# A change to a kernel

A Trainium2 kernel in raw Bass for eight cores. Each change is traced through the code before it is run; then its result is given, and at the end why.

## The inputs

From the reference program:

~~~python
kernel_name = 'mk_prb_d1_jaxref_1024_598236'
def setup_inputs(seed: int = 0):
    np.random.seed(seed)
    _w = jnp.asarray
    def _L0_attn_setup():
        import jax, jax.numpy as jnp
        import numpy as np
        D = 1024
        key = jax.random.key(seed)
        ks = jax.random.split(key, 7)
        s = D ** (-0.5)
        return {'x': jax.random.normal(ks[0], (8, 2048, D), dtype=jnp.float32), 'Wq': jax.random.normal(ks[1], (D, D), dtype=jnp.float32) * s, 'bq': jax.random.normal(ks[2], (D,), dtype=jnp.float32) * 0.01, 'Wk': jax.random.normal(ks[3], (D, D), dtype=jnp.float32) * s, 'bk': jax.random.normal(ks[4], (D,), dtype=jnp.float32) * 0.01, 'Wv': jax.random.normal(ks[5], (D, D), dtype=jnp.float32) * s, 'bv': jax.random.normal(ks[6], (D,), dtype=jnp.float32) * 0.01}
    _L0_attn_in = _L0_attn_setup()
    def _L0_ffn_setup():
        import jax, jax.numpy as jnp
        import numpy as np
        B, S, H, E = (2, 8192, 1024, 8)
        SCALE = 0.5
        key = jax.random.key(seed)
        k1, k2 = jax.random.split(key)
        x = jax.random.normal(k1, (B, S, H), dtype=jnp.float32)
        gate_w = jax.random.normal(k2, (E, H), dtype=jnp.float32) * 0.02
        coeff = SCALE * (1.0 + 0.05 * jnp.arange(E, dtype=jnp.float32))
        expert_w = coeff[:, None, None] * jnp.eye(H, dtype=jnp.float32)
        return {'x': x, 'gate_w': gate_w, 'expert_w': expert_w}
    _L0_ffn_in = _L0_ffn_setup()
    _d = {
        "L0_attn_x": _L0_attn_in["x"],
        "L0_attn_Wq": _L0_attn_in["Wq"],
        "L0_attn_bq": _L0_attn_in["bq"],
        "L0_attn_Wk": _L0_attn_in["Wk"],
        "L0_attn_bk": _L0_attn_in["bk"],
        "L0_attn_Wv": _L0_attn_in["Wv"],
        "L0_attn_bv": _L0_attn_in["bv"],
        "L0_ffn_gate_w": _L0_ffn_in["gate_w"],
        "L0_ffn_expert_w": _L0_ffn_in["expert_w"],
    }
    _x0 = _d["L0_attn_x"]
    _d["L0_attn_x"] = jax.random.normal(jax.random.fold_in(jax.random.key(seed), 1), (8, 4096, 1024), dtype=_x0.dtype)
    del _x0
    return _d
~~~

## The kernel

This version passes the check below. Parts that the changes do not touch are left out, as marked.

~~~python
import contextlib
import numpy as np
import ml_dtypes
import concourse.bass as bass
import concourse.mybir as mybir
from concourse.bass_utils import run_bass_kernel_spmd
F32 = mybir.dt.float32
BF16 = mybir.dt.bfloat16
U32 = mybir.dt.uint32
U8 = mybir.dt.uint8
Act = mybir.ActivationFunctionType
Alu = mybir.AluOpType
AX = mybir.AxisListType.X
S = 4096
D = 1024
E = 8
NT = S // 128
NB = S // 256
NP = 16 * NB
LEAD = 20
NX = 39
C0 = 104
R0 = 90
ROUTE_AT = {R0 + s: k for k, s in enumerate((0, 2, 3, 4, 5, 6, 7, 9))}
PRE = 8
G0 = -LEAD
def half(n):
    return 2 * C0 + 1 + 29 * n // 4
def units_before(c):
    if c <= 0:
        return PRE + max(0, c - G0) * 5 // 8
    return min(4 * NT, units_before(0) + c * 5 // 4)
def early(i):
    return i % 2 == 0 and 12 <= i
T_AT = {half(n): n for n in range(NX)}
H0_AT = {half(n) + 2: n for n in range(NX)}
H1_AT = {half(n) + 4: n for n in range(NX)}
BASE_AT = {c + 1: u // 4 for c in range(G0, NP)
           for u in range(units_before(c), units_before(c + 1)) if u % 4 == 3}
BASE_AT[-LEAD] = 1
LAST = max(NP, half(NX - 1) // 2 + 6)
GROUPS = [(i,) for i in range(4)] + [(i, i + 1) for i in range(4, NT, 2)]
STAT_AFTER = {2: 5, 3: 6, 4: 7}
STAT_AFTER.update({i: i // 2 + 5 for i in range(6, NT - 6, 2)})
def sub_step(b, k):
    return 16 * b + (-3, -2, -1)[k] if k < 3 else 16 * b + 2 * k - 5
SUB_AT = {sub_step(b, k): 8 * b + k for b in range(NB) for k in range(8)}
def build_nc():
    nc = bass.Bass("TRN2", target_bir_lowering=False, dynamic_dma_scratch_size=4096)
    def ext(name, shape, dt=F32):
        return nc.dram_tensor(name, shape, dt, kind="ExternalInput").ap()
    x_h = ext("x", [S, D])
    wq_h = ext("wq", [D, D])
    wk_h = ext("wk", [D, D])
    wv_h = ext("wvT", [D, D])
    ew_h = ext("ewp", [E * 256, 4096])
    gw_h = ext("gwb", [128, E * D])
    bqc_h = ext("bqc", [128, 8])
    bkc_h = ext("bkc", [128, 8])
    bvb_h = ext("bvb", [128, D])
    idm_h = ext("idm", [128, 128])
    idmb_h = ext("idmb", [128, 128], BF16)
    rc_h = ext("rc", [128, 288])
    tri_h = ext("tri", [128, 256], BF16)
    zb_h = ext("zb", [128, D], BF16)
    zf_h = ext("zf", [128, D])
    out_h = nc.dram_tensor("out", [S + 128, D], F32, kind="ExternalOutput").ap()
    s_Q = nc.dram_tensor("s_Q", [NB, 128, 2048], BF16, kind="Internal").ap()
    s_xnb = nc.dram_tensor("s_xnb", [S + 128, D], BF16, kind="Internal").ap()
    s_W = nc.dram_tensor("s_W", [E * 256, 4096], BF16, kind="Internal").ap()
    base = 4224
    RB = base + 131072
    def at(name, shape, dt, off):
        return nc.alloc_sbuf_tensor_at(name, shape, dt, offset=off)
    V = at("V", [128, NT * D], BF16, base)
    xnT = at("xnT", [128, NT * D], BF16, base + 65536)
    ring = at("ring", [128, LEAD * 512], F32, RB)
    Qb = at("Qb", [128, 2 * 2048], BF16, RB + 40960)
    run = at("run", [128, 512], F32, RB + 49152)
    acc = at("acc", [128, 512], F32, RB + 51200)
    stag = at("stag", [128, 2 * D], F32, RB + 53248)
    ZB = RB + 61440
    Wv = at("Wv", [128, 8 * D], BF16, RB)
    Wq = at("Wq", [128, 8 * D], BF16, RB + 16384)
    Wk = at("Wk", [128, 8 * D], BF16, RB + 32768)
    Mt = at("Mt", [128, 8 * D], BF16, RB)
    Qst = at("Qst", [128, 2 * 4096], BF16, RB + 16384)
    xin = at("xin", [128, 6 * D], F32, RB + 49152)
    xnb = at("xnb", [128, 4 * D], BF16, RB + 73728)
    bvb = at("bvb_s", [128, D], F32, ZB + 20480)
    gx = at("gx", [128, D], F32, ZB + 24576)
    g0x = at("g0x", [128, D], F32, RB + 43008)
    px1 = at("px1", [128, 3 * D], F32, RB + 49152)
    G1 = at("G1", [128, 3 * D], F32, ZB)
    G2 = at("G2", [128, 4 * D], F32, ZB + 12288)
    px = at("px", [128, 3 * D], F32, ZB)
    rc = at("rc_s", [128, 288], F32, ZB)
    tri = at("tri_s", [128, 256], BF16, ZB + 1152)
    mxr = at("mxr", [128, 32], F32, ZB + 1664)
    keyr = at("keyr", [128, 256], F32, ZB + 1792)
    kmr = at("kmr", [128, 32], F32, ZB + 2816)
# ... lines 102 to 120 left out
    SB = ZB + 28672
# ... lines 122 to 143 left out
    dump = at("dump", [128, D], U8, SB + 2912)
    V3 = V[:].rearrange("p (t f) -> p t f", t=NT)
    xnT4 = xnT[:].rearrange("p (t c s) -> p t c s", t=NT, c=8)
    Qb4 = Qb[:].rearrange("p (a c q) -> p a c q", a=2, c=8)
    ringP = ring[:].bitcast(BF16)
    EPS, ZERO, ONE = cst[:, 0:1], cst[:, 1:2], cst[:, 2:3]
# ... lines 150 to 152 left out
    def slot(j):
        o = 512 * (j % LEAD)
        return ring[:, o:o + 512]
    def ptile(c, t, q):
        o = 1024 * (c % LEAD) + 256 * t + 128 * q
        return ringP[:, o:o + 128]
    with contextlib.ExitStack() as es:
        def sem(name):
            return es.enter_context(nc.semaphore(name))
        pO = [es.enter_context(nc.psum_tensor(f"pO{q}", [128, D], F32)) for q in range(2)]
        pS = es.enter_context(nc.psum_tensor("pS", [128, D], F32))
        pM = es.enter_context(nc.psum_tensor("pM", [128, 512], F32))
        pE = es.enter_context(nc.psum_tensor("pE", [128, 512], F32))
# ... lines 166 to 179 left out
        a_xnb = sem("a_xnb")
        st_xnb = [sem(f"st_xnb{p}") for p in range(4)]
        t_tp = sem("t_tp")
        v_xnT = sem("v_xnT")
        a_xnT = sem("a_xnT")
        t_V = sem("t_V")
        v_V = sem("v_V")
        t_u = sem("t_u")
        a_u = sem("a_u")
# ... lines 189 to 197 left out
        a_Q = sem("a_Q")
        st_Q = [sem(f"st_Q{p}") for p in range(2)]
        ld_g1 = sem("ld_g1")
        ld_px = [sem(f"ld_px{p}") for p in range(3)]
        v_pd = sem("v_pd")
        ld_g2 = sem("ld_g2")
        ld_g7 = sem("ld_g7")
        v_g2 = sem("v_g2")
# ... lines 206 to 248 left out
        def _(sy):
            def load_x(i):
                p = i % 6
                sy.dma_start(xin[:, p * D:(p + 1) * D],
                             x_h[i * 128:(i + 1) * 128, :]).then_inc(ld_x[p], 16)
            def g_row(e):
                return gw_h[:, e * D:(e + 1) * D]
            load_x(0)
            sy.dma_start(identb[:], idmb_h).then_inc(ld_id, 16)
# ... lines 258 to 267 left out
            def x_used(i):
                sy.wait_ge(a_xnb, i + 1)
                if early(i):
                    sy.wait_ge(v_x, (i - 12) // 2 + 1)
            def store_xn(i):
                p = i % 4
                sy.dma_start(s_xnb[i * 128:(i + 1) * 128, :],
                             xnb[:, p * D:(p + 1) * D]).then_inc(st_xnb[p], 16)
            for i in range(NT - 6):
                x_used(i)
                load_x(i + 6)
# ... lines 279 to 282 left out
            def load_px(i):
                p = (i + 2) % 3
                if i >= 3:
                    sy.wait_ge(v_pd, i - 2)
                sy.dma_start(px1[:, p * D:(p + 1) * D],
                             x_h[i * 128:(i + 1) * 128, :]).then_inc(ld_px[p], 16)
# ... lines 289 to 292 left out
            for k, e in ((2, 0), (0, 2), (1, 3)):
                sy.dma_start(G1[:, k * D:(k + 1) * D], g_row(e)).then_inc(ld_g1, 16)
            x_used(30)
            load_px(1)
            store_xn(30)
            x_used(31)
            store_xn(31)
            for i in range(2, NT):
                load_px(i)
            sy.dma_start(s_xnb[S:S + 128, :], zb_h).then_inc(ld_z, 16)
            sy.dma_start(out_h[S:S + 128, :], zf_h).then_inc(ld_z, 16)
            def load_rx(i):
                p = i % 3
                if i >= 3:
                    sy.wait_ge(st_base[p], 16 * (i // 3))
                sy.dma_start(px[:, p * D:(p + 1) * D],
                             x_h[i * 128:(i + 1) * 128, :]).then_inc(ld_rx[p], 16)
            sy.wait_ge(v_pd, NT)
            sy.dma_start(G2[:, 3 * D:4 * D], g_row(7)).then_inc(ld_g7, 16)
            load_rx(0)
            load_rx(1)
            sy.wait_ge(v_g2, 1)
            load_rx(2)
            for i in range(NT):
                p = i % 3
                sy.wait_ge(a_base, i + 1)
                sy.dma_start(out_h[i * 128:(i + 1) * 128, :],
                             px[:, p * D:(p + 1) * D]).then_inc(st_base[p], 16)
                if i + 3 < NT:
                    load_rx(i + 3)
            for p in range(3):
                sy.wait_ge(st_base[p], 16 * ((NT + 2 - p) // 3))
            sy.dma_start(rc[:], rc_h).then_inc(ld_rc, 16)
            sy.dma_start(tri[:], tri_h).then_inc(ld_rc, 16)
# ... lines 327 to 339 left out
        def _(g):
            def load_wqk(n):
                wt, wh = (Wq, wq_h) if n < 8 else (Wk, wk_h)
                k = n % 8
                g.dma_start(wt[:, k * D:(k + 1) * D],
                            wh[k * 128:(k + 1) * 128, :]).then_inc(ld_wqk, 16)
            g.wait_ge(ld_x[0], 16)
            for k in range(8):
                g.dma_start(Wv[:, k * D:(k + 1) * D],
                            wv_h[k * 128:(k + 1) * 128, :]).then_inc(ld_wv[k], 16)
            for k, ts in enumerate(GROUPS):
                if k < 4:
                    continue
# ... lines 353 to 364 left out
            def cast_w(n):
                r = slice(64 * n, 64 * n + 64)
                g.dma_start(s_W[r, :].rearrange("r (k f) -> (r k) f", f=D),
                            ew_h[r, :].rearrange("r (k f) -> (r k) f", f=D)
                            ).then_inc(cw, 16)
# ... lines 370 to 377 left out
                        g.wait_ge(t_l, G // 8)
                    g.tensor_tensor(acc[:], P0, P1, op=Alu.add).then_inc(p_sum, 1)
                else:
                    g.wait_ge(p_sum, G)
                    g.tensor_tensor(acc[:], acc[:], P0, op=Alu.add).then_inc(p_add, 1)
                    adds += 1
                    g.wait_ge(p_add, adds)
                    g.tensor_tensor(acc[:], acc[:], P1, op=Alu.add).then_inc(p_sum, 1)
                if G % 8 == 7:
                    g.wait_ge(p_sum, G + 1)
                    g.tensor_tensor(acc[:, 0:256], acc[:, 0:256], acc[:, 256:512],
                                    op=Alu.add).then_inc(p_fold, 1)
            added = 0
            scattered = 0
            def all_scattered():
                if scattered >= 1:
                    g.wait_ge(st_y[0], 16 * ((scattered + 1) // 2))
                if scattered >= 2:
                    g.wait_ge(st_y[1], 16 * (scattered // 2))
            def add_out(b, q):
                i = 2 * b + q
                g.wait_ge(a_O, i + 1)
                g.wait_ge(st_base[i % 3], 16 * (i // 3 + 1))
                g.dma_start(out_h[i * 128:(i + 1) * 128, :], stag[:, q * D:(q + 1) * D],
                            accum_op=Alu.add).then_inc(st_out, 16)
            def gather_w(n, h):
                if n >= 1:
                    g.wait_ge(t_H, 2 * (n - 1) + h + 1)
                g.indirect_dma_start(
                    We[:, h * 4096:(h + 1) * 4096], None,
                    s_W, bass.IndirectOffsetOnAxis(widx[:, 2 * n + h:2 * n + h + 1], 0)
                ).then_inc(ld_w[h], 16)
            def gather_x(n):
                if n >= 1:
                    g.wait_ge(t_xT, n)
                g.indirect_dma_start(
                    xg[:], None, s_xnb, bass.IndirectOffsetOnAxis(perm[:, n:n + 1], 0)
                ).then_inc(ld_xg, 16)
            def scatter_y(n):
                g.wait_ge(a_y, 2 * n + 2)
                g.wait_ge(st_out, 16 * added)
                all_scattered()
                g.indirect_dma_start(
                    out_h, bass.IndirectOffsetOnAxis(perm[:, n:n + 1], 0),
                    ye[:, (n % 2) * D:(n % 2 + 1) * D], None,
                    compute_op=Alu.add).then_inc(st_y[n % 2], 16)
            pending = []
            for c in range(-LEAD, LAST + 1):
                G = (c + 3) // 2
                if c % 2 == 1 and 0 <= G < 8 * NB and G % 8 > 1:
                    psum(G)
                if c % 16 == 15 and 0 <= (c + 1) // 2 < 8 * NB:
                    psum((c + 1) // 2)
                if c % 16 == 0 and 0 <= c < NP:
                    psum(c // 2 + 1)
                n = (c + 18) // 3
                if c % 3 == 0 and 0 <= n < 32:
                    cast_w(n)
                if c == R0 + 10:
                    g.wait_ge(v_perm, 1)
                    for p in range(4):
                        g.wait_ge(st_xnb[p], 16 * 8)
                    g.wait_ge(ld_z, 32)
                    gather_x(0)
                    g.wait_ge(v_perm, 2)
                    g.wait_ge(cw, 16 * 32)
                    gather_w(0, 0)
                    gather_w(0, 1)
                    for p in range(3):
                        g.wait_ge(st_base[p], 16 * ((NT + 2 - p) // 3))
                if c % 16 == 0 and 16 <= c < NP:
                    pending.append(c // 16 - 1)
                due = pending and not C0 <= c <= half(NX - 1) // 2
                for h in (2 * c - 1, 2 * c):
                    if h in T_AT and T_AT[h] + 1 < NX:
                        gather_x(T_AT[h] + 1)
                    if h in H0_AT and H0_AT[h] + 1 < NX:
                        gather_w(H0_AT[h] + 1, 0)
                        due = pending
                    if h in H1_AT and H1_AT[h] + 1 < NX:
                        gather_w(H1_AT[h] + 1, 1)
                if due:
                    b = pending.pop()
                    all_scattered()
                    add_out(b, 0)
                    add_out(b, 1)
                    added += 2
                for h in (2 * c - 2, 2 * c - 1):
                    if h in H1_AT:
                        scatter_y(H1_AT[h])
                        scattered += 1
            g.wait_ge(st_out, 32 * (NB - 1))
            g.wait_ge(st_y[0], 16 * 20)
            g.wait_ge(st_y[1], 16 * 19)
        @blk.vector
        def _(v):
            v.memset(cst[:, 0:1], 1e-5)
            v.memset(cst[:, 1:2], 0.0).then_inc(v_cst, 1)
            v.memset(ONE, 1.0)
            v.memset(logit[:], 0.0)
            def stat(k):
                ts = GROUPS[k]
                for i in ts:
                    p = i % 6
                    v.wait_ge(ld_x[p], 16 * (i // 6 + 1))
                    if i >= 4:
                        v.drain()
                    for h in range(2):
                        o = (i % 4) * 12 + 6 * h
                        v.bn_stats(st6[:, o:o + 6],
                                   xin[:, p * D + h * 512:p * D + (h + 1) * 512])
                v.drain()
                for i in ts:
                    o = (i % 4) * 12
                    v.bn_aggr(mv[:, 2 * i:2 * i + 2], st6[:, o:o + 12])
                v.drain()
                a, b = ts[0], ts[-1] + 1
                mvk = mv[:, 2 * a:2 * b].rearrange("p (i m) -> p i m", m=2)
                v.tensor_scalar(nmean[:, a:b], mvk[:, :, 0], -1.0, None,
                                op0=Alu.mult).then_inc(v_stat, 1)
            def unit(xt, row, i, out):
                v.drain()
                v.scalar_tensor_tensor(dump[:], xt, nmean[:, i:i + 1], row,
                                       op0=Alu.add, op1=Alu.mult, accum_out=out)
            def pass1(i):
                p = (i + 2) % 3
                v.wait_ge(ld_px[p], 16 * (i // 3 + 1))
                xt = px1[:, p * D:(p + 1) * D]
                if not early(i):
                    unit(xt, gx[:], i, logit[:, 8 * i + 1:8 * i + 2])
                unit(xt, G1[:, 0:D], i, logit[:, 8 * i + 2:8 * i + 3])
                unit(xt, G1[:, D:2 * D], i, logit[:, 8 * i + 3:8 * i + 4])
                v.drain()
                v.sem_inc(v_pd, 1)
            for k in range(4):
                stat(k)
            for i in range(4):
                v.wait_ge(t_tp, i + 1)
                v.tensor_copy(xnT[:, i * D:(i + 1) * D], (pMb, pEb)[i % 2][:]
                              ).then_inc(v_xnT, 1)
            stat(4)
            v.wait_ge(ld_bv, 16)
            pV = [pO[0], pO[1], pS]
            for i in range(NT):
                v.wait_ge(t_V, i + 1)
                v.tensor_tensor(V[:, i * D:(i + 1) * D], pV[i % 3][:], bvb[:],
                                op=Alu.add).then_inc(v_V, 1)
                if i in STAT_AFTER:
                    stat(STAT_AFTER[i])
                if i == 7:
                    v.wait_ge(ld_gx, 32)
                    v.tensor_tensor(gx[:], gx[:], g0x[:], op=Alu.subtract).then_inc(v_gx, 1)
                if i == 8:
                    v.wait_ge(ld_c, 48)
                    v.tensor_copy(bqb, bqc[:])
                    v.tensor_copy(bkb, bkc[:]).then_inc(v_pre, 1)
                if i % 2 == 1 and i + 5 < NT and early(i + 5):
                    p = (i + 5) % 6
                    unit(xin[:, p * D:(p + 1) * D], gx[:], i + 5,
                         logit[:, 8 * i + 41:8 * i + 42])
                    v.drain()
                    v.sem_inc(v_x, 1)
                if i == 29:
                    v.wait_ge(ld_g1, 48)
                    for k in range(2):
                        v.tensor_tensor(G1[:, k * D:(k + 1) * D], G1[:, k * D:(k + 1) * D],
                                        G1[:, 2 * D:3 * D], op=Alu.subtract)
                if i == 30:
                    pass1(0)
            for i in range(1, NT):
                pass1(i)
            v.wait_ge(a_cq, 1)
            v.wait_ge(ld_g2, 48)
            for k in range(4):
                if k == 3:
                    v.wait_ge(ld_g7, 16)
                op = v.tensor_tensor(G2[:, k * D:(k + 1) * D], G2[:, k * D:(k + 1) * D],
                                     G1[:, 2 * D:3 * D], op=Alu.subtract)
            op.then_inc(v_g2, 1)
            def unit2(u):
                i, r = divmod(u, 4)
                p = i % 3
                if r == 0:
                    v.wait_ge(ld_rx[p], 16 * (i // 3 + 1))
                unit(px[:, p * D:(p + 1) * D], G2[:, r * D:(r + 1) * D], i,
                     logit[:, 8 * i + 4 + r:8 * i + 5 + r])
                if r == 3:
                    v.drain()
                    v.sem_inc(v_rd, 1)
            for u in range(PRE):
                unit2(u)
            def runmax(j):
                k = j % 16
                b = j // 16
                v.wait_ge(a_S, j + 1)
                ps = pS[:, (j % 2) * 512:(j % 2 + 1) * 512]
                if k == 0:
                    if b >= 1:
                        v.wait_ge(t_mT, b)
                    v.tensor_copy(run[:], ps).then_inc(v_max, 1)
                else:
                    v.drain()
                    v.tensor_tensor(run[:], run[:], ps, op=Alu.max).then_inc(v_max, 1)
                if k == 15:
                    v.drain()
                    v.tensor_tensor(run[:, 0:256], run[:, 0:256], run[:, 256:512],
                                    op=Alu.max).then_inc(v_fold, 1)
            def rowmax(b):
                v.wait_ge(t_mT, b + 1)
                v.tensor_reduce(mx[:], pM[:, 0:256].rearrange("p (q k) -> p q k", q=2),
                                axis=AX, op=Alu.max)
                v.drain()
                v.tensor_tensor(mx[:], mx[:], cq[:, 2 * b:2 * b + 2], op=Alu.add)
                v.drain()
                v.tensor_tensor(mx[:], mx[:], cq[:, 2 * b:2 * b + 2],
                                op=Alu.subtract).then_inc(v_mx, 1)
            def sub(G):
                if G % 8 == 0:
                    v.wait_ge(t_mB, G // 8 + 1)
                o = 512 * ((2 * G) % LEAD)
                s4 = ring[:, o:o + 1024].rearrange("p (t q) -> p t q", t=4)
                v.tensor_tensor(s4, s4, pM[:, 256:512].unsqueeze(1).to_broadcast([128, 4, 256]),
                                op=Alu.subtract).then_inc(v_sub, 1)
            L3 = logit[:].rearrange("p (i e) -> p i e", e=8)
            key3 = keyr[:].rearrange("p (i e) -> p i e", e=8)
            oh_ie = ohr[:].rearrange("p (e i) -> p i e", e=8)
            oh_ei = ohr[:].rearrange("p (e i) -> p e i", e=8)
            cnt3 = cpr[:, 0:256].rearrange("p (e i) -> p e i", e=8)
# ... lines 606 to 615 left out
            def mid(ap, n):
                return ap.unsqueeze(1).to_broadcast([128, n, ap.shape[1]])
            def last(ap, n):
                return ap.unsqueeze(2).to_broadcast([128, ap.shape[1], n])
            def route(k):
                v.drain()
# ... lines 622 to 633 left out
                if k == 1:
# ... lines 635 to 640 left out
                    v.drain()
                    v.tensor_tensor(exr[:], Fr[:], cpr[:, 0:256], op=Alu.subtract)
                    v.tensor_tensor(cm3, last(N8, 32), mid(J128, 8), op=Alu.is_gt)
                    v.drain()
# ... lines 645 to 647 left out
                    v.drain()
                    v.tensor_tensor(B8, BI8, TT8, op=Alu.subtract)
                if k == 2:
                    v.scalar_tensor_tensor(
                        B8, B8, 128.0, exr[:].rearrange("p (e i) -> p e i", e=8)[:, :, 0],
                        op0=Alu.mult, op1=Alu.subtract)
                    v.tensor_tensor(ofr[:], exr[:], cpr[:, 256:512], op=Alu.add)
                    v.drain()
# ... lines 656 to 704 left out
            for c in range(-LEAD, LAST + 1):
# ... lines 706 to 717 left out
                for u in range(units_before(c), units_before(c + 1)):
                    unit2(u)
                if c in ROUTE_AT:
                    route(ROUTE_AT[c])
            v.drain()
            v.wait_ge(ld_fin, 32)
            for q in range(2):
                v.wait_ge(t_last, q + 1)
                v.scalar_tensor_tensor(fin[:, q * D:(q + 1) * D], pO[q][:], linv[:, q:q + 1],
                                       fin[:, q * D:(q + 1) * D], op0=Alu.mult,
                                       op1=Alu.add).then_inc(v_fin, 1)
        @blk.scalar
        def _(a):
            a.wait_ge(v_cst, 1)
            a.activation(lnv[:, 0:1], EPS, Act.Ln, bias=EPS, scale=1.0)
            def small(k):
                b, e = GROUPS[k][0], GROUPS[k][-1] + 1
                a.wait_ge(v_stat, k + 1)
                mvk = mv[:, 2 * b:2 * e].rearrange("p (i m) -> p i m", m=2)
                a.drain()
                a.activation(lnv[:, 0:e - b], mvk[:, :, 1], Act.Ln, bias=EPS, scale=1.0)
                a.drain()
                a.activation(rstd[:, b:e], lnv[:, 0:e - b], Act.Exp, bias=ZERO,
                             scale=-0.5).then_inc(a_rstd, 1)
            def norm(i):
                if i < 4:
                    a.drain()
                    a.activation(nmr[:, i:i + 1], nmean[:, i:i + 1], Act.Copy, bias=0.0,
                                 scale=rstd[:, i:i + 1])
                    a.drain()
                elif i % 2 == 0:
                    a.wait_ge(p_nmr, i // 2 - 1)
                if i >= 4:
                    a.wait_ge(t_tp, i - 3)
                    a.wait_ge(st_xnb[i % 4], 16 * (i // 4))
                a.activation(xnb[:, (i % 4) * D:(i % 4 + 1) * D],
                             xin[:, (i % 6) * D:(i % 6 + 1) * D], Act.Identity,
                             bias=nmr[:, i:i + 1], scale=rstd[:, i:i + 1]
                             ).then_inc(a_xnb, 1)
            tpb = [pMb, pEb]
            def keep(i):
                a.wait_ge(t_tp, i + 1)
                a.copy(xnT[:, i * D:(i + 1) * D], tpb[i % 2][:]).then_inc(a_xnT, 1)
            for i in range(4):
                small(i)
                norm(i)
            small(4)
            norm(4)
            norm(5)
            keep(4)
            keep(5)
            small(5)
            norm(6)
            norm(7)
            for i in range(6, NT):
                keep(i)
                if i % 2 == 0 and i + 2 < NT:
                    small(i // 2 + 3)
                if i + 2 < NT:
                    norm(i + 2)
            a.wait_ge(t_u, 1)
            a.copy(ub[:], pM[:, 48:56]).then_inc(a_u, 1)
            pX = [pO[0], pO[1], pS]
            a.wait_ge(v_V, NT)
            for p in range(4):
                a.wait_ge(st_xnb[p], 16 * 8)
            for k in range(3):
                a.dma_start(G2[:, k * D:(k + 1) * D],
                            gw_h[:, (4 + k) * D:(5 + k) * D]).then_inc(ld_g2, 16)
            for c in range(8):
                a.wait_ge(t_M, c + 1)
                a.copy(Mt[:, c * D:(c + 1) * D], pX[c % 3][:]).then_inc(a_M, 1)
            bank = [pO[0][:, 0:512], pO[0][:, 512:D], pO[1][:, 0:512], pO[1][:, 512:D],
                    pS[:, 0:512], pS[:, 512:D]]
            a.wait_ge(p_rs1, 1)
            def base(i):
                a.wait_ge(v_rd, i + 1)
                xp = px[:, (i % 3) * D:(i % 3 + 1) * D]
                a.activation(xp, xp, Act.Identity, bias=nmr[:, i:i + 1],
                             scale=rs1[:, i:i + 1]).then_inc(a_base, 1)
            a.wait_ge(t_vb, 1)
            a.copy(vb[:], pM[:, 0:9]).then_inc(a_vb, 1)
            a.wait_ge(a_vb, 1)
            a.activation(cq[:], pM[:, 16:48], Act.Identity, bias=vb[:, 8:9],
                         scale=1.0).then_inc(a_cq, 1)
            for k in range(64):
                gq, j = divmod(k, 8)
                a.wait_ge(t_Q, k + 1)
                if gq == 0:
                    dst = Qb4[:, :, j, :]
                else:
                    if gq >= 3 and j == 0:
                        a.wait_ge(st_Q[gq % 2], 32 * ((gq - 1) // 2))
                    dst = Qst[:].rearrange("p (g a c q) -> p g a c q", g=2, a=2, c=8)[
                        :, gq % 2, :, j, :]
                a.activation(dst, bank[k % 6].rearrange("p (a q) -> p a q", a=2),
                             Act.Identity, bias=vb[:, j:j + 1], scale=1.0).then_inc(a_Q, 1)
                if j == 7 and gq >= 1:
                    a.wait_ge(a_Q, k + 1)
                    for h in range(2):
                        a.dma_start(s_Q[2 * gq + h],
                                    Qst[:, (gq % 2) * 4096 + h * 2048:
                                        (gq % 2) * 4096 + (h + 1) * 2048]
                                    ).then_inc(st_Q[gq % 2], 16)
            base(0)
            def evict_x(n):
                a.wait_ge(t_xT, n + 1)
                if n >= 1:
                    a.wait_ge(t_H, 2 * n)
                a.copy(xgT[:], pEb[:]).then_inc(a_xT, 1)
            def evict_y(n, h):
                a.wait_ge(t_H, 2 * n + h + 1)
                if n >= 2 and h == 0:
                    a.wait_ge(st_y[n % 2], 16 * (n // 2))
                o = (n % 2) * D + h * 512
                a.copy(ye[:, o:o + 512], pE[:]).then_inc(a_y, 1)
            def evict_job(h):
                if h in T_AT:
                    evict_x(T_AT[h])
                if h in H0_AT:
                    evict_y(H0_AT[h], 0)
                if h in H1_AT:
                    evict_y(H1_AT[h], 1)
            for c in range(-LEAD, LAST + 1):
                if c % 16 == 15 and 0 <= c < NP - 1:
                    b = c // 16
                    a.wait_ge(v_l, b + 1)
                    a.wait_ge(t_PV, c + 1)
                    if b >= 1:
                        a.wait_ge(st_out, 32 * b)
                    for q in range(2):
                        a.activation(stag[:, q * D:(q + 1) * D], pO[q][:], Act.Copy,
                                     bias=0.0, scale=linv[:, q:q + 1]).then_inc(a_O, 1)
                evict_job(2 * c)
                j = c + LEAD
                if j < NP:
                    a.wait_ge(t_S, j + 1)
                    if c >= 0:
                        a.wait_ge(p_sum, c // 2 + 1)
                    if j == 8:
                        a.wait_ge(st_Q[1], 32 * 4)
                        a.wait_ge(st_Q[0], 32 * 3)
                    a.copy(slot(j), pS[:, (j % 2) * 512:(j % 2 + 1) * 512]).then_inc(a_S, 1)
                    if j % 16 == 15 and j // 16 + 2 < NB:
                        b = j // 16 + 2
                        a.dma_start(Qb[:, (b % 2) * 2048:(b % 2 + 1) * 2048],
                                    s_Q[b]).then_inc(ld_Qb[b % 2], 16)
                if c - 1 in SUB_AT:
                    G = SUB_AT[c - 1]
                    a.wait_ge(v_sub, G + 1)
                    o = 512 * ((2 * G) % LEAD)
                    src = ring[:, o:o + 1024].rearrange("p (a s) -> p a s", a=2)
                    dst = ringP[:, 2 * o:2 * o + 2048].rearrange(
                        "p (a s) -> p a s", a=2)[:, :, 0:512]
                    a.activation(dst, src, Act.Exp, bias=ZERO,
                                 scale=1.0 / 32.0).then_inc(a_P, 1)
# ... lines 874 to 877 left out
        def _(t):
            t.wait_ge(ld_id, 16)
            tpb = [pMb, pEb]
            def turn(i):
                t.wait_ge(a_xnb, i + 1)
                if i >= 6:
                    t.wait_ge(a_xnT, i - 5)
                elif i >= 2:
                    t.wait_ge(v_xnT, i - 1)
                for dc in range(8):
                    tr = t.transpose(tpb[i % 2][:, dc * 128:(dc + 1) * 128],
                                     xnb[:, (i % 4) * D + dc * 128:
                                         (i % 4) * D + (dc + 1) * 128], identb[:])
                tr.then_inc(t_tp, 1)
            pX = [pO[0], pO[1], pS]
            def vmm(i, dc):
                for h in range(2):
                    mm = t.matmul(pX[i % 3][:, h * 512:(h + 1) * 512], xnT4[:, i, dc, :],
                                  Wv[:, dc * D + h * 512:dc * D + (h + 1) * 512],
                                  start=(dc == 0), stop=(dc == 7))
                return mm
            for i in range(3):
                turn(i)
            t.wait_ge(v_xnT, 3)
            for dc in range(8):
# ... lines 903 to 905 left out
                for i in range(3):
                    mm = vmm(i, dc)
                    if dc == 7:
                        mm.then_inc(t_V, 1)
            for i in range(3, NT):
                if 3 < i < NT - 1:
                    turn(i + 1)
                t.wait_ge(v_xnT, 4) if i == 3 else t.wait_ge(a_xnT, i - 3)
                t.wait_ge(v_V, i - 2)
                for dc in range(8):
                    mm = vmm(i, dc)
# ... lines 917 to 927 left out
            for c in range(8):
                if c < 3:
                    t.wait_ge(v_V, (NT - 1, NT, NT - 2)[c])
                else:
                    t.wait_ge(a_M, c - 2)
# ... lines 933 to 944 left out
            for ec in range(8):
                t.matmul(pM[:, 8:9], bkb[:, ec:ec + 1].to_broadcast([128, 128]),
                         bqb[:, ec:ec + 1], start=(ec == 0), stop=(ec == 7))
            for i in range(NT):
                for dc in range(8):
                    mm = t.matmul(pM[:, 16 + i:17 + i], xnT4[:, i, dc, :], ub[:, dc:dc + 1],
# ... lines 951 to 978 left out
            def pv(c):
# ... lines 980 to 984 left out
                if c == NP - 1:
                    for q in range(2):
# ... lines 987 to 992 left out
                        mm.then_inc(t_last, 1)
                    return
                for kt in range(2):
                    for q in range(2):
# ... lines 997 to 1000 left out
                                          V3[:, 2 * k + kt, h * 512:(h + 1) * 512],
                                          start=(k + kt == 0), stop=(k == 15 and kt == 1))
                mm.then_inc(t_PV, 1)
            def turn_xg(n):
                t.wait_ge(ld_xg, 16 * (n + 1))
                t.wait_ge(a_y, 2 * n) if n else t.wait_ge(v_perm, 1)
                for dc in range(8):
                    tr = t.transpose(pEb[:, dc * 128:(dc + 1) * 128],
                                     xg[:, dc * 128:(dc + 1) * 128], identb[:])
                tr.then_inc(t_xT, 1)
            def expert(n, h):
                t.wait_ge(ld_w[h], 16 * (n + 1))
                t.wait_ge(a_xT, n + 1) if h == 0 else t.wait_ge(a_y, 2 * n + 1)
                for dc in range(8):
                    mm = t.matmul(pE[:], xgT[:, dc * 128:(dc + 1) * 128],
                                  We[:, h * 4096 + dc * 512:h * 4096 + (dc + 1) * 512],
                                  start=(dc == 0), stop=(dc == 7))
                mm.then_inc(t_H, 1)
            def job(h):
                if h in T_AT:
                    turn_xg(T_AT[h])
                if h in H0_AT:
                    expert(H0_AT[h], 0)
                if h in H1_AT:
                    expert(H1_AT[h], 1)
            for c in range(-LEAD, LAST + 1):
                if 0 <= c < NP:
                    pv(c)
                job(2 * c)
                if c + LEAD < NP:
                    scores(c + LEAD)
                b = (c + 4) // 16
                if (c + 4) % 16 == 0 and 0 <= b < NB:
                    t.wait_ge(v_fold, b + 1)
                    if b == 0:
                        t.wait_ge(a_cq, 1)
                    else:
                        t.wait_ge(v_sub, 8 * b)
                    if b >= 2:
                        t.wait_ge(v_l, b - 1)
                    for q in range(2):
                        tr = t.transpose(pM[:, q * 128:(q + 1) * 128],
                                         run[:, q * 128:(q + 1) * 128], ident[:])
                    tr.then_inc(t_mT, 1)
                b = (c + 3) // 16
                if (c + 3) % 16 == 0 and 0 <= b < NB:
                    t.wait_ge(v_mx, b + 1)
                if (c + 3) % 16 == 0 and b >= 1:
                    t.wait_ge(p_fold, b)
                    for q in range(2):
                        lm = t.matmul(pM[:, q:q + 1], acc[:, q * 128:(q + 1) * 128],
                                      ONE, start=True, stop=True)
                    lm.then_inc(t_l, 1)
                if (c + 3) % 16 == 0 and 0 <= b < NB:
                    for q in range(2):
                        tr = t.transpose(pM[:, 256 + q * 128:256 + (q + 1) * 128],
                                         mx[:, q:q + 1].to_broadcast([128, 128]), ident[:])
                    tr.then_inc(t_mB, 1)
                if c == R0 + 1:
                    t.wait_ge(v_oh, 1)
                    t.matmul(pE[:, 0:256], tri[:, 128:256], ohr[:], start=True, stop=True)
                    t.matmul(pE[:, 256:512], tri[:, 0:128], ohr[:],
                             start=True, stop=True).then_inc(t_cnt, 1)
                if c == R0 + 8:
                    t.wait_ge(v_inv, 2)
                    for i in range(NT):
                        mm = t.matmul(pE[:, 0:78], Ar[:, i * 128:(i + 1) * 128],
                                      Bvr[:, i * 78:(i + 1) * 78],
                                      start=(i == 0), stop=(i == NT - 1))
                    mm.then_inc(t_inv, 1)
                job(2 * c + 1)
    return nc
def _host_inputs(inputs):
    f32 = np.float32
    bf = ml_dtypes.bfloat16
    def arr(n):
        return np.asarray(inputs[n], f32)
    ew = arr("L0_ffn_expert_w")
    p = np.arange(128, dtype=f32)
    rc = np.zeros((128, 288), f32)
    rc[:, 0:8] = 8 - np.arange(8)
    rc[:, 8:40] = 128 * np.arange(32)
    rc[:, 40:79] = 128 * np.arange(1, 40)
    rc[:, 79:118] = np.arange(39)
    rc[:, 118:150] = np.arange(1, 33)
    rc[:, 150:278] = np.arange(128)
    rc[:, 278] = p
    rc[:, 279] = S + 128 + p
    rc[:, 280] = 2 * p
    tri = np.zeros((128, 256), f32)
    tri[:, 0:128] = p[:, None] < p[None, :]
    tri[:, 128:256] = 1.0
    ewp = ew.reshape(E, 2, 512, 8, 128).transpose(0, 4, 1, 3, 2).reshape(E * 256, 4096)
    return {
        "wq": np.ascontiguousarray(arr("L0_attn_Wq")),
        "wk": np.ascontiguousarray(arr("L0_attn_Wk")),
        "wvT": np.ascontiguousarray(arr("L0_attn_Wv").T),
        "ewp": np.ascontiguousarray(ewp),
        "gwb": np.ascontiguousarray(np.broadcast_to(
            arr("L0_ffn_gate_w").reshape(1, E * D), (128, E * D))),
        "bqc": np.ascontiguousarray(arr("L0_attn_bq").reshape(8, 128).T),
        "bkc": np.ascontiguousarray(arr("L0_attn_bk").reshape(8, 128).T),
        "bvb": np.ascontiguousarray(np.broadcast_to(arr("L0_attn_bv"), (128, D))),
        "idm": np.eye(128, dtype=f32),
        "idmb": np.eye(128, dtype=bf),
        "rc": rc,
        "tri": tri.astype(bf),
        "zb": np.zeros((128, D), bf),
        "zf": np.zeros((128, D), f32),
    }
_NC_CACHE = {}
def kernel(L0_attn_x, L0_attn_Wq, L0_attn_bq, L0_attn_Wk, L0_attn_bk,
           L0_attn_Wv, L0_attn_bv, L0_ffn_gate_w, L0_ffn_expert_w):
    inputs = dict(L0_attn_Wq=L0_attn_Wq, L0_attn_bq=L0_attn_bq,
                  L0_attn_Wk=L0_attn_Wk, L0_attn_bk=L0_attn_bk, L0_attn_Wv=L0_attn_Wv,
                  L0_attn_bv=L0_attn_bv, L0_ffn_gate_w=L0_ffn_gate_w,
                  L0_ffn_expert_w=L0_ffn_expert_w)
    shared = _host_inputs(inputs)
    x = np.asarray(L0_attn_x, np.float32)
    in_maps = []
    for b in range(8):
        m = dict(shared)
        m["x"] = np.ascontiguousarray(x[b])
        in_maps.append(m)
    if S not in _NC_CACHE:
        _NC_CACHE[S] = build_nc()
    nc = _NC_CACHE[S]
    res = run_bass_kernel_spmd(nc, in_maps, core_ids=list(range(8)))
    return np.stack([np.asarray(r["out"], np.float32)[:S] for r in res.results])
~~~

## The check

Each version is built for the chip and then run in the instruction-level simulator with its race detector on. The run must end, and the outputs must be finite and agree with the reference within bounds. A version can fail by a data race, a semaphore race, a deadlock, NaN or inf, wrong values, a read of memory that it has not written, or a refusal by the build. The simulator fills memory that was never written with NaN and refuses most reads of bytes that still belong to an earlier tile.

## Change 1, to the kernel above

~~~diff
--- before.py
+++ after.py
@@ -19,13 +19,13 @@
 NP = 16 * NB
 LEAD = 20
 NX = 39
-C0 = 104
+C0 = 106
 R0 = 90
-ROUTE_AT = {R0 + s: k for k, s in enumerate((0, 2, 3, 4, 5, 6, 7, 9))}
+ROUTE_AT = {R0 + s: k for k, s in enumerate((0, 3, 4, 5, 6, 7, 8, 11))}
 PRE = 8
 G0 = -LEAD
 def half(n):
-    return 2 * C0 + 1 + 29 * n // 4
+    return 2 * C0 + 1 + 27 * n // 4
 def units_before(c):
     if c <= 0:
         return PRE + max(0, c - G0) * 5 // 8
@@ -40,7 +40,7 @@
 BASE_AT[-LEAD] = 1
 LAST = max(NP, half(NX - 1) // 2 + 6)
 GROUPS = [(i,) for i in range(4)] + [(i, i + 1) for i in range(4, NT, 2)]
-STAT_AFTER = {2: 5, 3: 6, 4: 7}
+STAT_AFTER = {0: 4, 2: 5, 3: 6, 4: 7}
 STAT_AFTER.update({i: i // 2 + 5 for i in range(6, NT - 6, 2)})
 def sub_step(b, k):
     return 16 * b + (-3, -2, -1)[k] if k < 3 else 16 * b + 2 * k - 5
@@ -433,7 +433,7 @@
                 n = (c + 18) // 3
                 if c % 3 == 0 and 0 <= n < 32:
                     cast_w(n)
-                if c == R0 + 10:
+                if c == R0 + 12:
                     g.wait_ge(v_perm, 1)
                     for p in range(4):
                         g.wait_ge(st_xnb[p], 16 * 8)
@@ -515,7 +515,6 @@
                 v.wait_ge(t_tp, i + 1)
                 v.tensor_copy(xnT[:, i * D:(i + 1) * D], (pMb, pEb)[i % 2][:]
                               ).then_inc(v_xnT, 1)
-            stat(4)
             v.wait_ge(ld_bv, 16)
             pV = [pO[0], pO[1], pS]
             for i in range(NT):
@@ -537,14 +536,11 @@
                          logit[:, 8 * i + 41:8 * i + 42])
                     v.drain()
                     v.sem_inc(v_x, 1)
-                if i == 29:
-                    v.wait_ge(ld_g1, 48)
-                    for k in range(2):
-                        v.tensor_tensor(G1[:, k * D:(k + 1) * D], G1[:, k * D:(k + 1) * D],
-                                        G1[:, 2 * D:3 * D], op=Alu.subtract)
-                if i == 30:
-                    pass1(0)
-            for i in range(1, NT):
+            v.wait_ge(ld_g1, 48)
+            for k in range(2):
+                v.tensor_tensor(G1[:, k * D:(k + 1) * D], G1[:, k * D:(k + 1) * D],
+                                G1[:, 2 * D:3 * D], op=Alu.subtract)
+            for i in range(NT):
                 pass1(i)
             v.wait_ge(a_cq, 1)
             v.wait_ge(ld_g2, 48)
@@ -778,12 +774,6 @@
             a.wait_ge(t_u, 1)
             a.copy(ub[:], pM[:, 48:56]).then_inc(a_u, 1)
             pX = [pO[0], pO[1], pS]
-            a.wait_ge(v_V, NT)
-            for p in range(4):
-                a.wait_ge(st_xnb[p], 16 * 8)
-            for k in range(3):
-                a.dma_start(G2[:, k * D:(k + 1) * D],
-                            gw_h[:, (4 + k) * D:(5 + k) * D]).then_inc(ld_g2, 16)
             for c in range(8):
                 a.wait_ge(t_M, c + 1)
                 a.copy(Mt[:, c * D:(c + 1) * D], pX[c % 3][:]).then_inc(a_M, 1)
@@ -812,6 +802,13 @@
                         :, gq % 2, :, j, :]
                 a.activation(dst, bank[k % 6].rearrange("p (a q) -> p a q", a=2),
                              Act.Identity, bias=vb[:, j:j + 1], scale=1.0).then_inc(a_Q, 1)
+                if k == 15:
+                    a.wait_ge(v_V, NT)
+                    for p in range(4):
+                        a.wait_ge(st_xnb[p], 16 * 8)
+                    for k in range(3):
+                        a.dma_start(G2[:, k * D:(k + 1) * D],
+                                    gw_h[:, (4 + k) * D:(5 + k) * D]).then_inc(ld_g2, 16)
                 if j == 7 and gq >= 1:
                     a.wait_ge(a_Q, k + 1)
                     for h in range(2):
@@ -1056,12 +1053,12 @@
                         tr = t.transpose(pM[:, 256 + q * 128:256 + (q + 1) * 128],
                                          mx[:, q:q + 1].to_broadcast([128, 128]), ident[:])
                     tr.then_inc(t_mB, 1)
-                if c == R0 + 1:
+                if c == R0 + 2:
                     t.wait_ge(v_oh, 1)
                     t.matmul(pE[:, 0:256], tri[:, 128:256], ohr[:], start=True, stop=True)
                     t.matmul(pE[:, 256:512], tri[:, 0:128], ohr[:],
                              start=True, stop=True).then_inc(t_cnt, 1)
-                if c == R0 + 8:
+                if c == R0 + 10:
                     t.wait_ge(v_inv, 2)
                     for i in range(NT):
                         mm = t.matmul(pE[:, 0:78], Ar[:, i * 128:(i + 1) * 128],
~~~

### Trace

1. The diff, in order.
- Constants: `C0` 104→106, `ROUTE_AT` offsets to 0,3,4,5,6,7,8,11, `half` slope 29/4→27/4. These shift the expert jobs (`pE`, `xg`, `We`, `ye`) and the routing steps.
- `STAT_AFTER` gains `0: 4`. The later hunk removing `stat(4)` before the V loop belongs with it (`st6`, `mv`, `v_stat`).
- Pool: the first gathers move from `R0 + 10` to `R0 + 12`.
- Vector: the G1 subtraction and `pass1(0)` move out of the V loop to after it (`G1`, `px1`, `v_pd`).
- Scalar: the `v_V`/`st_xnb` waits and three G2 loads leave the place before the Mt copies and go inside `for k in range(64)` at `k == 15`.
- TensorE: the count matmuls move to `R0 + 2`, the inverse matmuls to `R0 + 10`.

2. Job spacing. `half(0)` is 213, `half(1)` is 219, `half(2)` is 226, `half(38)` is 213 + 1026//4 = 469. The smallest gap is 6 and a job spans offsets 0, 2, 4, so no two phases share an h. `LAST` is max(256, 469//2 + 6 = 240) = 256, so the last H1 at h = 473 (c = 236) still runs and is scattered. The `add_out` pop happens at every H0, about every 3.4 steps, inside the 16 steps scalar allows before `a.wait_ge(st_out, 32 * b)`. After c = 234, `due` is unrestricted again. The spacing closes.

3. Routing. TensorE count at c = 92 follows route(0) at 90, and route(1) is at 93. The inverse matmul is at 100, after route(6) at 98, and route(7) is at 101. Gathers begin at 102; the first transpose is job h = 213, c = 106. The bodies of route are partly left out, but the relative order of each printed consumer and step is kept, with `v_oh`, `v_inv` and `v_perm` still waited on.

4. Does moving G1 and `pass1(0)` strand anyone? Sync's `load_px(3)` waits `v_pd` ≥ 1, now after V(31). V(31) needs tile 31 normalised, and sync issues `store_xn(30)` and `store_xn(31)` before `load_px(2)`, so V(31) does not wait on sync's blocked point. The subtraction still waits `ld_g1` 48, and `unit` begins with `v.drain()` before reading G1. No cycle here.

5. Does `stat(4)` after V(0) make a cycle? Group 4 is tiles 4 and 5; scalar's `small(4)` waits `v_stat` ≥ 5, then `norm(4)`. V(0) waits `t_V` ≥ 1, incremented at dc = 7 of the first matmul group. The printed turns are 0..2 and, from `if 3 < i < NT - 1`, 5..31. So `turn(3)` and `turn(4)` sit in omitted lines. `turn(3)` must precede TensorE's own `t.wait_ge(v_xnT, 4)`, since Vector's copy of tile 3 waits for it. If `turn(4)` were also in lines 903 to 905, it would wait `a_xnb` ≥ 5 ahead of the dc = 7 matmul and the cycle would close. It could equally follow `vmm(3, ...)` in lines 917 onward, where V(0) is already free. The deciding line is left out, so this stays a possible deadlock. The v_stat order itself stays 4, 5, 6.

6. G2 loads: memory. G2 spans ZB+12288 to ZB+28672; its first three rows cover `xnb` (ZB+12288..20480) and `bvb` (ZB+20480..24576). The loads still follow `v_V` NT (last bvb read) and all `st_xnb` 128 (last store reads of xnb). The TensorE reads of `xnb` precede the matmuls behind `v_V`. Vector reads G2 after `ld_g2` 48, which scalar supplies after `a_cq`, so no cycle arises. The destination closes.

7. G2 loads: the loop variable. The new block reads `for k in range(3):` inside `for k in range(64):`. Python has one `k` in that function, so after the inner loop `k` is 2 for the remainder of trip 15. The values `gq` and `j` were computed before, 1 and 7. What still uses `k` in this trip?

The next lines are `if j == 7 and gq >= 1:` (true) and `a.wait_ge(a_Q, k + 1)`. In trip 15 this becomes a wait for `a_Q` ≥ 3, where it was 16. The outer iterator then hands out 16, so trips 16 to 63 are unaffected; trip 7 has gq = 0 and no store. The damage is this one wait.

8. What does that wait protect? Trips 8..15 write `Qst` half `gq % 2 = 1`, one j per trip, through `a.activation(dst, ...)`. Then two `a.dma_start(s_Q[2 * gq + h], Qst[:, 4096 + h * 2048 : ...])` read that same half, each spanning all eight j blocks. With `a_Q` ≥ 3 only activations 0..2 are proved finished, none of them writers of Qst.

Could another wait order it? `t_Q` ≥ 16 might imply earlier evictions through the six `bank` slots: matmul 15 reuses bank 15 % 6 = 3, previously read by activation 9. Even if the omitted TensorE code waits as tightly as that bank reuse requires, it covers activations through 9 only. Nothing requires activation 15 to have finished, and TensorE's wait for trip 15 comes before that activation. The inserted `v_V` and `st_xnb` waits concern Vector and older stores. No drain lies between. The G2 DMAs ahead in the queue order nothing.

Does issue order on ScalarE suffice? The Trainium skill's PSUM page says the sequencer waits only for prior instructions to be dispatched, not completed, and its DMA page puts a DMA's semaphore wait on the issuing sequencer before dispatch. So the DMA can read Qst columns while activation 15 is still writing them. This is unordered write and read of SBUF.

9. Weighing. Step 8's fault is fixed by printed lines: the store of s_Q[2] and s_Q[3] reads Qst with no ordering behind the last activations. The detector should report it even if timing happened to deliver good values. Step 5's deadlock would come earlier in the run, but it depends on an omitted placement. Wrong values or NaN from stale Qst would come after the detector's report. The forecast is a data race on Qst between ScalarE's activation at trip 15 and its store DMA, with deadlock as the second possibility.

Verdict before the run: it fails with a data race (chance of passing: 4 in 100).

### Result

The version failed with a data race.

~~~text
RaceCondition: Single-core race (core 0)
READ(Qst_54) without proper synchronization with prior op WRITE(Qst_54) which is Activation instruction #123, but this READ is only synchronized with Activation instructions through #122. The current op is SDMA packets on HWDGE queue of Activation (qActDynamicHW) engines 0,1,2,3,4,5,6,7,8,9,10,11,12,13,14,15 (#3 on engine 0).
Prior Instruction I-4288 : ACT Activation out=[dt.bfloat16@Qst_54_set+4608:[[8192, 128], [2048, 2], [1, 256]]] in=[dt.float32@pS_set:[[1024, 128], [1, 512]], dt.float32@vb_100_set+2:[[9, 128], [1, 1]], 1, 0] func=ActivationFunctionType.Identity  update:S[a_Q]++1
Current Instruction I-4308 : ACT DMACopy out=[dt.bfloat16@s_Q_set+524288:[[2048, 128], [1, 2048]]] in=[dt.bfloat16@Qst_54_set+4096:[[8192, 128], [1, 2048]]] queue=qActDynamicHW mode=Copy oob_is_err=True cce_op=AluOpType.bypass single_packet=False ant_dge_precooked=True  update:S[st_Q1]+=16
~~~

## Trying a fix

Steps 7 and 8 found this fault: the inner `for k in range(3)` leaves `k` at 2, so trip 15 waits for `a_Q` ≥ 3. The message pairs that trip's activation I-4288, writing `Qst`, with store I-4308 to `s_Q` offset 524288, which is `s_Q[2]`. Renaming the inner variable restores the wait for 16.

~~~diff
--- before.py
+++ after.py
@@ -807,7 +807,7 @@
                     for p in range(4):
                         a.wait_ge(st_xnb[p], 16 * 8)
-                    for k in range(3):
-                        a.dma_start(G2[:, k * D:(k + 1) * D],
-                                    gw_h[:, (4 + k) * D:(5 + k) * D]).then_inc(ld_g2, 16)
+                    for r in range(3):
+                        a.dma_start(G2[:, r * D:(r + 1) * D],
+                                    gw_h[:, (4 + r) * D:(5 + r) * D]).then_inc(ld_g2, 16)
                 if j == 7 and gq >= 1:
                     a.wait_ge(a_Q, k + 1)
~~~

With `k` kept at 15 the store waits for `a_Q` ≥ 16, which includes the activation that the message names; the G2 loads and the count of 48 on `ld_g2` are unchanged. The patch adds no wait. The remaining risk is a second fault later in the run, in the routing steps or expert jobs whose bodies are partly left out. The run got past the V loop's start, so the possible deadlock of step 5 is unlikely. Chance of passing: 85 in 100.

The patched version passed the check.

The run confirms that the rename cures the fault: the store waits for 16 again, with no order beyond what the line asked for before the change. The patched version, not run on a chip, keeps the whole change and gives up nothing. The first try's "that trip's activation I-4288" is false: 4608 is 4096 + 2 × 256, so `j` is 2 and the write is trip 10's. The printed lines show no second place to mend.

## Why change 1 failed

The rule is in the Trainium skill's PSUM and DMA pages: the sequencer waits for earlier engine instructions to be dispatched, not completed, and a DMA's ordering comes from a semaphore wait on its issuing engine. So, with no drain between, only the threshold of `a.wait_ge(a_Q, k + 1)` orders the store in this kernel after all eight writes of its half of `Qst`. Before the change the G2 loop stood outside the 64-trip loop, which protected `k`. On a chip the store is equally unordered and could save stale `Qst`; whether it would is not run.

The trace in hindsight. The forecast was right. Step 7 decided it: "`k` is 2 for the remainder of trip 15". Step 8 then predicted coverage "through 9 only", which fits the write of trip 10 as the first one left unordered; that bound rested on left-out TensorE waits and was stated conditionally. Step 9 named trip 15's write as the racing one; the message names the earliest of the six left unordered (trips 10 to 15), from the same cause. Step 5's possible deadlock rested on the left-out placement of `turn(4)`. The patched version keeps `STAT_AFTER = {0: 4, ...}` and passed, so that cycle does not occur. Step 3 relied on partly unseen `route` bodies; the patched version keeps those offsets too, which settles the doubt in the simulator only.

To carry over. When a block with its own Python loop moves inside another loop, check whether it rebinds the outer variable, and recompute each later wait threshold and slice in that trip that uses it.
